# Rebalancing chunk splitting, held shared-FFN units and routing work across the engines

A Trainium2 kernel in raw Bass, reviewed for correctness before it was run.

## The reference

~~~python
import numpy as np
import jax
import jax.numpy as jnp
def _softmax(x, axis=-1):
    return jax.nn.softmax(x, axis=axis)
def _gelu(x):
    return jax.nn.gelu(x, approximate=True)
def _silu(x):
    return jax.nn.silu(x)
def _sigmoid(x):
    return jax.nn.sigmoid(x)
def _layernorm(x, axis=-1, eps=1e-05):
    m = jnp.mean(x, axis=axis, keepdims=True)
    v = jnp.var(x, axis=axis, keepdims=True)
    return (x - m) / jnp.sqrt(v + eps)
def _scatter_add(tgt, idx, src, axis=0):
    return tgt.at[idx].add(src)
def _segment_sum(src, seg, n):
    return jax.ops.segment_sum(src, seg, n)
kernel_name = 'mk_flamingo_gated_d1_seqx_r4_712323'
def setup_inputs(seed: int=0):
    np.random.seed(seed)
    _w = jnp.asarray
    def _rec_inputs():
        import jax
        import jax.numpy as jnp
        _rk = jax.random.key(seed)
        x = -0.000125 + 0.9999 * jax.random.normal(jax.random.fold_in(_rk, 1), (2, 1024, 256), jnp.float32)
        _lenS = 1024 - jax.random.randint(jax.random.fold_in(_rk, 7), (2,), 0, max(1, 1024 // 4) + 1, jnp.int32)
        _lenS2 = 77 - jax.random.randint(jax.random.fold_in(_rk, 8), (2,), 0, max(1, 77 // 4) + 1, jnp.int32)
        _ctx_1024P = jax.random.normal(jax.random.fold_in(_rk, 11), (2, 16, 256), jnp.float32)
        _ctx_1024c = jax.random.dirichlet(jax.random.fold_in(_rk, 511), 0.3 * jnp.ones((16,), jnp.float32), (2, 77))
        _ctx_1024t = jnp.einsum('bsk,bkd->bsd', _ctx_1024c, _ctx_1024P)
        _ctx_1024t = _ctx_1024t * jax.lax.rsqrt(jnp.mean(jnp.square(_ctx_1024t)) + 1e-12) * 0.953939
        ctx_1024 = -1.52775e-05 + 0.999936 * (_ctx_1024t + 0.3 * jax.random.normal(jax.random.fold_in(_rk, 611), (2, 77, 256), jnp.float32))
        _validS = jnp.arange(1024)[None, :] < _lenS[:, None]
        _validS2 = jnp.arange(77)[None, :] < _lenS2[:, None]
        _causal = jnp.tril(jnp.ones((1024, 1024), dtype=bool))
        mask_BxS2_bk0 = jnp.logical_not(jnp.broadcast_to(_validS2[:, :], (2, 77)))
        _g = jax.random.normal(jax.random.fold_in(_rk, 9001), (2, 1), jnp.float32)
        _g = jnp.sign(_g) * jnp.maximum(jnp.abs(_g), 1.0) + (_g == 0) * 1.0
        g_xattn = _g[0]
        g_ffn = _g[1]
        return (x, ctx_1024, mask_BxS2_bk0, g_xattn, g_ffn)
    x, ctx_1024, mask_BxS2_bk0, g_xattn, g_ffn = _rec_inputs()
    def _L0_xattn_setup():
        import jax, jax.numpy as jnp
        import numpy as np
        B, L1, L2, H = (16, 512, 512, 256)
        key = jax.random.key(seed)
        kx, ky, km, kw, kb = jax.random.split(key, 5)
        x = jax.random.normal(kx, (B, L1, H), dtype=jnp.float32)
        y = jax.random.normal(ky, (B, L2, H), dtype=jnp.float32)
        y_mask = jax.random.randint(km, (B, L2), 0, 8) == 0
        stdv = 1.0 / np.sqrt(H)
        W = jax.random.uniform(kw, (H, H), minval=-stdv, maxval=stdv, dtype=jnp.float32)
        b = jax.random.uniform(kb, (H,), minval=-stdv, maxval=stdv, dtype=jnp.float32)
        return {'x': x, 'y': y, 'y_mask': y_mask, 'W': W, 'b': b}
    _L0_xattn_all = _L0_xattn_setup()
    _L0_xattn_in = {k: v for k, v in _L0_xattn_all.items() if k in ('W', 'b')}
    del _L0_xattn_all
    def _L0_ffn_setup():
        import jax, jax.numpy as jnp
        import numpy as np
        E = 8
        TOPK = 2
        H = 256
        I = 256
        ISH = I * 2
        B, S = (2, 256)
        key = jax.random.key(seed)
        ks = jax.random.split(key, 7)
        s = 0.02
        return {'hidden_states': jax.random.normal(ks[0], (B, S, H), jnp.float32), 'w_router': jax.random.normal(ks[1], (H, E), jnp.float32) * s, 'fc1_w': jax.random.normal(ks[2], (E, H, 2 * I), jnp.float32) * s, 'fc2_w': jax.random.normal(ks[3], (E, I, H), jnp.float32) * s, 'gate_w': jax.random.normal(ks[4], (H, ISH), jnp.float32) * s, 'up_w': jax.random.normal(ks[5], (H, ISH), jnp.float32) * s, 'down_w': jax.random.normal(ks[6], (ISH, H), jnp.float32) * s}
    _L0_ffn_all = _L0_ffn_setup()
    _L0_ffn_in = {k: v for k, v in _L0_ffn_all.items() if k in ('w_router', 'fc1_w', 'fc2_w', 'gate_w', 'up_w', 'down_w')}
    del _L0_ffn_all
    return {'x': x, 'ctx_1024': ctx_1024, 'mask_BxS2_bk0': mask_BxS2_bk0, 'g_xattn': g_xattn, 'g_ffn': g_ffn, 'L0_xattn_W': _L0_xattn_in['W'], 'L0_xattn_b': _L0_xattn_in['b'], 'L0_ffn_w_router': _L0_ffn_in['w_router'], 'L0_ffn_fc1_w': _L0_ffn_in['fc1_w'], 'L0_ffn_fc2_w': _L0_ffn_in['fc2_w'], 'L0_ffn_gate_w': _L0_ffn_in['gate_w'], 'L0_ffn_up_w': _L0_ffn_in['up_w'], 'L0_ffn_down_w': _L0_ffn_in['down_w']}
def reference(x, ctx_1024, mask_BxS2_bk0, g_xattn, g_ffn, L0_xattn_W, L0_xattn_b, L0_ffn_w_router, L0_ffn_fc1_w, L0_ffn_fc2_w, L0_ffn_gate_w, L0_ffn_up_w, L0_ffn_down_w):
    import jax
    import jax.numpy as jnp
    def _L0_xattn_ref(x, y, y_mask, W, b):
        import jax, jax.numpy as jnp
        import numpy as np
        B, L1, L2, H = (16, 512, 512, 256)
        x_proj = jax.nn.relu(jnp.einsum('bih,oh->bio', x, W) + b)
        y_proj = jax.nn.relu(jnp.einsum('bjh,oh->bjo', y, W) + b)
        scores = jnp.einsum('bih,bjh->bij', x_proj, y_proj)
        scores = jnp.where(y_mask[:, None, :], -jnp.inf, scores)
        alpha = jax.nn.softmax(scores, axis=-1)
        matched_seq = jnp.einsum('bij,bjh->bih', alpha, y)
        return matched_seq
    def _L0_ffn_ref(hidden_states, w_router, fc1_w, fc2_w, gate_w, up_w, down_w):
        import jax, jax.numpy as jnp
        import numpy as np
        E = 8
        TOPK = 2
        H = 256
        I = 256
        ISH = I * 2
        B, S = (2, 256)
        orig_shape = hidden_states.shape
        x = hidden_states.reshape(-1, orig_shape[-1])
        logits = x @ w_router
        top_logits, top_idx = jax.lax.top_k(logits, TOPK)
        scores = jax.nn.softmax(top_logits, axis=-1)
        flat_idx = top_idx.reshape(-1)
        sorted_idx = jnp.argsort(flat_idx)
        permuted = x[sorted_idx // TOPK]
        eid = flat_idx[sorted_idx]
        out_perm = jnp.zeros((permuted.shape[0], orig_shape[-1]), x.dtype)
        for e in range(E):
            m = (eid == e).astype(x.dtype)[:, None]
            h1 = permuted * m @ fc1_w[e]
            proj, gate = jnp.split(h1, 2, axis=-1)
            out_perm = out_perm + jax.nn.silu(proj) * gate @ fc2_w[e]
        unperm = jnp.zeros_like(out_perm).at[sorted_idx].set(out_perm)
        moe_out = (unperm.reshape(-1, TOPK, orig_shape[-1]) * scores[:, :, None]).sum(axis=1)
        moe_out = moe_out.reshape(orig_shape)
        shared = jax.nn.silu(hidden_states @ gate_w) * (hidden_states @ up_w) @ down_w
        return moe_out + shared
    x = x + jnp.tanh(g_xattn[0]) * _L0_xattn_ref(_layernorm(x, axis=-1), ctx_1024, mask_BxS2_bk0, L0_xattn_W, L0_xattn_b)
    x = x + jnp.tanh(g_ffn[0]) * _L0_ffn_ref(_layernorm(x, axis=-1), L0_ffn_w_router, L0_ffn_fc1_w, L0_ffn_fc2_w, L0_ffn_gate_w, L0_ffn_up_w, L0_ffn_down_w)
    return x
_drawn_inputs = setup_inputs
def setup_inputs(seed=0):
    import zlib
    import numpy as np
    out = dict(_drawn_inputs(seed))
    spreads = {}
    factors = {'L0_ffn_w_router': 7.616,
     'L0_ffn_fc1_w': 6.574,
     'L0_ffn_fc2_w': 6.602,
     'L0_ffn_gate_w': 3.303,
     'L0_ffn_up_w': 3.307,
     'L0_ffn_down_w': 3.268}
    for name, (base, spread) in spreads.items():
        noise = np.random.default_rng([zlib.crc32(name.encode()), seed]).standard_normal(out[name].shape)
        drawn = base * np.exp(spread * noise) if base else spread * noise
        out[name] = jnp.asarray(drawn.astype(out[name].dtype))
    for name, factor in factors.items():
        out[name] = (out[name] * factor).astype(out[name].dtype)
    return out
~~~

## The kernel before

This version passed the check below.

Parts that the change does not touch are left out, as marked.

~~~python
import concourse.bass as bass
from concourse import mybir
from contextlib import ExitStack
F32 = mybir.dt.float32
F32R = mybir.dt.float32r
BF16 = mybir.dt.bfloat16
I32 = mybir.dt.int32
U8 = mybir.dt.uint8
ALU = mybir.AluOpType
ACT = mybir.ActivationFunctionType
X = mybir.AxisListType.X
P = 128
B, S, D = 2, 1024, 256
J = 77
E, I = 8, 256
F = 512
TOK = B * S
NT = TOK // P
TB = S // P
NG = 8
GT = NT // NG
GN = GT * P
K = D // P
FC = F // P
NS = 4
SN = TOK // NS
ST = SN // P
UNITS = NS * FC
REGION = TOK + P
PAD_ROW = E * REGION
ROW = D + 4
N_TILES = (2 * TOK + E * (P - 1)) // P
NOWHERE = 1.0e6
BIG = 1.0e30
EPS = 1e-5
SCH = 6
WCH = 3 * E
CHUNKS = SCH + WCH
SLOTS = 4
LOADS = 8
SMALL = 2 + K + K * E
NH = 2
HT = NT // NH
IN_A = 7
HELD = 2
U0 = UNITS - HELD
MID = tuple(IN_A + 2 * i for i in range(5))
LAST = tuple(range(CHUNKS - 3, CHUNKS))
LATER = {3: 1, 4: 1, 5: 1, 6: 1, 7: 1, 8: 1, 9: 2, 10: 2, 11: 2, 12: 3}
ORDER = list(range(SCH + 8)) + list(range(SCH + 12, CHUNKS)) + list(range(SCH + 8, SCH + 12))
def build(nc, x, ctx_t, ctx_in, mask, small, W_t, chunks, out):
    rows = nc.dram_tensor("rows", [PAD_ROW + P, ROW], F32).ap()
    parts = nc.dram_tensor("parts", [2 * TOK, D], F32).ap()
    x_v = x.rearrange("b (p t) d -> b p t d", t=TB)
    out_v = out.rearrange("b (p t) d -> b p t d", t=TB)
    parts_v = parts.rearrange("(k g p t) d -> k g p t d", k=2, g=NS, t=ST)
    with ExitStack() as ctx:
        here = [16640]
        def at_byte(name, shape, dt, byte):
            return nc.alloc_sbuf_tensor_at(name, shape, dt, offset=byte)
        def sb(name, shape, dt=F32):
# ... lines 62 to 68 left out
        def sem(name):
            return ctx.enter_context(nc.semaphore(name))
# ... lines 71 to 167 left out
        t_w = sb("t_w", [P, N_TILES], I32)
        t_off = sb("t_off", [P, N_TILES], I32)
        t_offf = sb("t_offf", [P, N_TILES])
        dst_tmp = sb("dst_tmp", [P, N_TILES])
        dst = sb("dst", [P, N_TILES], I32)
        w_t = sb("w_t", [P, N_TILES])
        pad_rows = sb("pad_rows", [P, ROW])
        assert here[0] <= 229376, here[0]
        bank = [ctx.enter_context(nc.psum_tensor(f"bank{i}", [P, 512], F32)) for i in range(8)]
        GU = ((bank[0], bank[1]), (bank[2], bank[3]))
        BD = ((bank[4], bank[7]), (bank[5], bank[6]), (bank[4], bank[7]), (bank[5], bank[6]))
        BP = (bank[1], bank[7])
        M_H, M_Y, M_A, M_X = (bank[2], bank[3]), (bank[4], bank[7]), bank[1], bank[0]
        names = """const_i const_c const_r const_m stats1 mean1 var_first pre1 rstd1 xn_first xn_ready yp_ps yp_r tanh_g tg_half mask_b wr_h wr_l
            xt_ps xt_h xt_l wt_h wt_l y_h y_l xp_ps xp sc_ps sc_in sc_max sc_exp eT_ps eT_h eT_l mt_ps s_inv resid stats2 mean2 pre2 pow2 rstd2 h_ready
            hT_ps ht_h ht_l lg_ps lg_read rt picked rank_ps placed wts low_expert w_sign w_tanh fields slots t_expm scattered pads tb tiles_known
            chunk_h chunk_lp chunk_lv gate_ps up_ps sil prod act_h act_l dn_ps dn_added
            xT_ps xT_h xT_l h1_ps m_sil m_prod aT_ps aT_h aT_l y2_ps y_sb dst_t dst_f w_f
            low_added done last_ps outs""".split()
        s = {n: sem(n) for n in names}
        x_in = [sem(f"x_in{g}") for g in range(NG)]
        small_in, wt_in, yT_in, y_in, mask_in = (sem(n) for n in ("small_in", "wt_in", "yT_in", "y_in", "mask_in"))
        chunk_in = [sem(f"chunk_in{i}") for i in range(CHUNKS // 2)]
        tile_in = [sem(f"tile_in{i}") for i in range(LOADS)]
        part_out = [sem(f"part_out{i}") for i in range(SLOTS)]
        low_in = [sem(f"low_in{g}") for g in range(NS)]
        high_in = [sem(f"high_in{g}") for g in range(NS)]
        def after(eng, name, value):
# ... lines 196 to 212 left out
        def chunks_at(slot_):
            return 1 if 1 <= slot_ <= IN_A else 0
        def cut_lo(eng, i):
            after(eng, "chunk_h", i + 1)
            raw_, hi_, lo_ = chunk_bufs(i)
            eng.tensor_tensor(out=lo_, in0=raw_, in1=hi_.bitcast(F32), op=ALU.subtract)\
                .then_inc(s["chunk_lp" if by_pool(i) else "chunk_lv"], 1)
        block = ctx.enter_context(nc.Block())
        @block.sync
        def _(sp):
# ... lines 223 to 236 left out
            after(sp, "const_r", 6)
            sp.dma_start(rows[PAD_ROW:PAD_ROW + P, :], pad_rows[:]).then_inc(s["pads"], 16)
            after(sp, "tb", 2)
            for e in range(E):
                c = sp.value_load(cnti[0:1, 0, e:e + 1], min_val=0, max_val=TOK)
                sp.dma_start(rows[bass.ds(c + e * REGION, P), :], pad_rows[:]).then_inc(s["pads"], 16)
            after(sp, "pads", 16 * (E + 1))
            after(sp, "scattered", 16 * 2 * NT)
            after(sp, "tiles_known", 3)
            for t in range(N_TILES):
                after(sp, "xT_ps", t - LOADS + 1)
                after(sp, "w_f", t - LOADS + 1)
                off = sp.value_load(t_off[0:1, t:t + 1], min_val=0, max_val=PAD_ROW)
                sp.dma_start(hrows[:, t % LOADS, :], rows[bass.ds(off, P), :]).then_inc(tile_in[t % LOADS], 16)
            for part, landed, buf in ((0, low_in, low_buf), (1, high_in, high_buf)):
                least = (TOK if part == 0 else 2 * TOK) // P // SLOTS
# ... lines 253 to 263 left out
            after(sp, "dn_added", TOK // P)
            sp.dma_start(out_v[B - 1, :, TB - 2:TB, :], acc[:, NT - 2:NT, :]).then_inc(s["outs"], 16)
            for p in range(SLOTS):
                sp.wait_ge(part_out[p], 16 * ((N_TILES + SLOTS - 1 - p) // SLOTS))
            after(sp, "outs", 16 * (NS + 1))
        @block.gpsimd
        def _(pool):
# ... lines 271 to 276 left out
            pre = {"1": 0, "2": 0}
            def rstd(which, sl, ve, mv, nm, rs):
                n = sl.stop - sl.start
                pool.tensor_scalar(ve[:, sl], mv[:, sl, 1], EPS, None, ALU.add).then_inc(s["pre" + which], 1)
                pool.tensor_scalar(nm[:, sl], mv[:, sl, 0], -1.0, None, ALU.mult).then_inc(s["pre" + which], 1)
                pre[which] += 2
                pool.wait_ge(s["pre" + which], pre[which])
                return pool.tensor_tensor(out=rs[:, sl], in0=ve[:, sl], in1=half[:, 0:n], op=ALU.pow)
            def rstd_first(g0, g1):
                pool.wait_ge(s["mean1"], g1)
                rstd("1", slice(GT * g0, GT * g1), ve1, mv1, nm1, rs1).then_inc(s["rstd1"], g1 - g0)
            def norm_first(g):
                after(pool, "rstd1", g + 1)
                after(pool, "xt_ps", g - 1)
                for j in range(GT):
                    i = GT * g + j
                    pool.tensor_scalar(xn[g % 2][:, j, :], acc[:, i, :], nm1[:, i:i + 1], rs1[:, i:i + 1],
                                       ALU.add, ALU.mult).then_inc(s["xn_ready"], 1)
            def rstd_second(g):
                pool.wait_ge(s["mean2"], g + 1)
                sl = slice(GT * g, GT * g + GT)
                rstd("2", sl, ve2, mv2, nm2, rs2).then_inc(s["pow2"], 1)
                pool.wait_ge(s["pow2"], g + 1)
                pool.tensor_tensor(out=nb2[:, sl], in0=nm2[:, sl], in1=rs2[:, sl], op=ALU.mult).then_inc(s["rstd2"], 1)
            after(pool, "var_first", 1)
            pool.tensor_tensor(out=rs1[:, 0:GT], in0=ve1[:, 0:GT], in1=half[:, 0:GT], op=ALU.pow).then_inc(s["rstd1"], 1)
            rstd_first(1, 2)
            pool.memset(ones[:], 1.0).then_inc(s["const_c"], 1)
            norm_first(1)
            rstd_first(2, 3)
            def constants():
                pool.wait_ge(s["const_c"], 1)
                pool.affine_select(out=before[:], in_=ones[:], compare_op=ALU.is_gt, fill=0.0, base=0,
                                   pattern=[[1, P]], channel_multiplier=-1).then_inc(s["const_c"], 1)
                for t_, step_, n_, base_, by_row in ((e_m8, 1, E, -E, 0), (e_reg, REGION, E, 0, 0),
                                                     (tix, 1, N_TILES, 0, 0), (e9, 1, E + 1, 0, 0),
                                                     (down3, -1, SLOTS, SLOTS - 1, 0)):
                    pool.iota(t_[:], pattern=[[step_, n_]], base=base_, channel_multiplier=by_row,
                              allow_small_or_imprecise_dtypes=True).then_inc(s["const_c"], 1)
                pool.iota(hrows[:, :, D].rearrange("p (g t) -> p g t", g=NS), pattern=[[SN, NS], [1, ST]], base=0,
                          channel_multiplier=ST, allow_small_or_imprecise_dtypes=True).then_inc(s["const_r"], 1)
                pool.memset(pad_rows[:, 0:D], 0.0).then_inc(s["const_r"], 1)
                pool.memset(pad_rows[:, D:D + 1], NOWHERE).then_inc(s["const_r"], 1)
                pool.memset(pad_rows[:, D + 1:ROW], 0.0).then_inc(s["const_r"], 3)
            def weight_fields(h):
                sl = slice(HT * h, HT * h + HT)
                after(pool, "tg_half", 2)
                after(pool, "w_tanh", h + 1)
                pool.tensor_scalar(hrows[:, sl, D + 2], wsm[:, 3, sl], tgh[:, 0:1], tgh[:, 0:1], ALU.mult, ALU.add)\
                    .then_inc(s["fields"], 1)
                pool.tensor_scalar(hrows[:, sl, D + 3], wsm[:, 3, sl], tgh[:, 1:2], None, ALU.mult)\
                    .then_inc(s["fields"], 1)
            def scatter(h, n0, n1):
                if n0 == 0:
                    after(pool, "h_ready", HT * (h + 1))
                    after(pool, "fields", 2 * (h + 1))
                    after(pool, "low_expert", h + 1)
                    after(pool, "const_r", 6)
                    after(pool, "slots", h + 1)
                for n in range(n0, n1):
                    k, i = n % 2, n // 2
                    pool.indirect_dma_start(
                        out=rows, out_offset=bass.IndirectOffsetOnAxis(ap=slot[:, h, k, i:i + 1], axis=0),
                        in_=hrows[:, HT * h + i, :], in_offset=None, bounds_check=PAD_ROW - 1, oob_is_err=False,
                    ).then_inc(s["scattered"], 16)
            done = 0
            for t in range(NG):
                if t + 2 < NG:
                    norm_first(t + 2)
                if 0 <= t - 2:
                    rstd_second(t - 2)
                if t + 3 < NG:
                    rstd_first(t + 3, t + 4)
                if t == 0:
                    constants()
                for i in range(done, done + chunks_at(t - 1)):
                    cut_lo(pool, i)
                done += chunks_at(t - 1)
            for i in range(done, IN_A):
                cut_lo(pool, i)
            weight_fields(0)
            scatter(0, 0, 1)
            rstd_second(NG - 2)
            scatter(0, 1, 3)
            rstd_second(NG - 1)
            scatter(0, 3, 8)
            cut_lo(pool, MID[0])
            scatter(0, 8, 12)
            cut_lo(pool, MID[1])
            scatter(0, 12, 2 * HT)
            cut_lo(pool, MID[2])
            weight_fields(1)
            scatter(1, 0, 6)
            cut_lo(pool, MID[3])
            scatter(1, 6, 11)
            cut_lo(pool, MID[4])
            scatter(1, 11, 2 * HT)
            for i in LAST:
                cut_lo(pool, i)
            for t in range(N_TILES):
                after(pool, "dst_f", t + 1)
                after(pool, "y_sb", t + 1)
                pool.indirect_dma_start(
                    out=parts, out_offset=bass.IndirectOffsetOnAxis(ap=dst[:, t:t + 1], axis=0),
                    in_=y_out[:, t % SLOTS, :], in_offset=None, bounds_check=2 * TOK - 1, oob_is_err=False,
                ).then_inc(part_out[t % SLOTS], 16)
        @block.scalar
        def _(a):
            a.dma_start(acc[P // 2:P, 0:GT, :], x_v[0, P // 2:P, 0:GT, :]).then_inc(x_in[0], 16)
            a.dma_start(wt[:], W_t).then_inc(wt_in, 16)
            a.dma_start(yT[:], ctx_t).then_inc(yT_in, 16)
            a.dma_start(y_raw[:], ctx_in).then_inc(y_in, 16)
            def hi(out_, in_, name):
                return a.activation(out_, in_, ACT.Identity).then_inc(s[name], 1)
            def cut_hi(i):
                a.wait_ge(chunk_in[i // 2], 16)
                if i == IN_A:
                    after(a, "mt_ps", NG)
                if i == CHUNKS - 4:
                    after(a, "tiles_known", 3)
                hi(chunk_bufs(i)[1], chunk_bufs(i)[0], "chunk_h")
            a.wait_ge(small_in, 16)
            a.activation(tg[:], sm[:, 0:2], ACT.Tanh).then_inc(s["tanh_g"], 1)
            hi(wr[:, :, 0:E], wr_raw, "wr_h")
            a.wait_ge(wt_in, 16)
            hi(wt_hi[:], wt[:], "wt_h")
            def cut_context():
                a.wait_ge(y_in, 16)
                after(a, "tanh_g", 1)
# ... lines 406 to 427 left out
            def copy_eT(g):
                after(a, "eT_ps", g + 1)
                after(a, "mt_ps", g - 1)
                hi(eT_hi[g % 2][:], bank[3][0:J, 0:GN], "eT_h")
            def norm_second(g):
                after(a, "rstd2", g + 1)
                for j in range(GT):
                    i = GT * g + j
                    a.activation(hrows[:, i, 0:D], acc[:, i, :], ACT.Identity, bias=nb2[:, i:i + 1],
                                 scale=rs2[:, i:i + 1]).then_inc(s["h_ready"], 1)
            def turn_h(g):
                after(a, "hT_ps", g + 1)
                hi(ht_hi[:, :, g * GN:(g + 1) * GN], bank[5][:].rearrange("p (k n) -> p k n", k=K), "ht_h")
            def silu(n):
                after(a, "gate_ps", n + 1)
                after(a, "act_l", n - 1)
                a.activation(act[:, n % 2, :], GU[n % 2][0][:], ACT.Silu).then_inc(s["sil"], 1)
            def silu_hi(n):
                after(a, "prod", n + 1)
                after(a, "dn_ps", n - 1)
                hi(act_hi[:, n % 2, :], act[:, n % 2, :], "act_h")
            def weight_tanh(h):
                sl = slice(HT * h, HT * h + HT)
                after(a, "wts", 3 * (h + 1))
                a.activation(wsm[:, 3, sl], wsm[:, 2, sl], ACT.Tanh).then_inc(s["w_tanh"], 1)
            done = 0
            copy_xt(0)
# ... lines 455 to 470 left out
                if 4 <= t:
                    norm_second(t - 3)
                for i in range(done, done + chunks_at(t)):
                    cut_hi(i)
                done += chunks_at(t)
            norm_second(NG - 3)
            softmax_exp(NG - 1)
            turn_h(NG - 4)
            copy_eT(NG - 1)
            weight_tanh(0)
            silu(0)
            turn_h(NG - 3)
            norm_second(NG - 2)
            silu(1)
            silu_hi(0)
            turn_h(NG - 2)
            silu_hi(1)
            norm_second(NG - 1)
            silu(2)
            turn_h(NG - 1)
            silu_hi(2)
            i = IN_A
            for n in range(3, U0 - 1):
                if n == 5:
                    weight_tanh(1)
                silu(n)
                more = 3 if n < 6 else 2
                for j in range(i, i + more):
                    cut_hi(j)
                i += more
                silu_hi(n)
            def m_x(t, p):
                after(a, "xT_ps", t + 1)
                after(a, "h1_ps", t - 1)
                hi(m_xt_hi[:, p, :], M_X[:, 0:D], "xT_h")
            def m_silu(t, p):
                after(a, "h1_ps", t + 1)
                after(a, "aT_ps", t - 1)
                a.activation(act[:, p, 0:I], M_H[p][:, 0:I], ACT.Silu).then_inc(s["m_sil"], 1)
            def m_a(t, p):
                after(a, "aT_ps", t + 1)
# ... lines 512 to 546 left out
            after(a, "dn_added", TOK // P - 2)
            a.dma_start(out_v[B - 1, :, TB - ST:TB - 2, :], acc[:, NT - ST:NT - 2, :]).then_inc(s["outs"], 16)
        @block.vector
        def _(v):
            TT, TS, STT = v.tensor_tensor, v.tensor_scalar, v.scalar_tensor_tensor
            def lo(out_, in_, hi_, name):
                return TT(out_, in_, hi_.bitcast(F32), ALU.subtract).then_inc(s[name], 1)
            def stats_first(g):
                v.wait_ge(x_in[g], 16 if g else 32)
                for j in range(GT):
                    v.bn_stats(st1[:, GT * g + j, :], acc[:, GT * g + j, :]).then_inc(s["stats1"], 1)
# ... lines 558 to 561 left out
            def softmax_in(g):
                after(v, "sc_ps", g + 1)
                after(v, "eT_ps", g - 1)
                TT(s_in[g % 2][:], bank[2][:, 0:GT * J].rearrange("p (t j) -> p t j", t=GT),
                   bc_mid(mbias[:, batch_of(g), :], GT), ALU.add).then_inc(s["sc_in"], 1)
                after(v, "sc_in", g + 1)
                v.tensor_reduce(s_max[:, GT * g:GT * g + GT], s_in[g % 2][:], X, ALU.max, negate=True)\
# ... lines 569 to 573 left out
            def residual(g):
                after(v, "mt_ps", g + 1)
                after(v, "s_inv", g + 1)
                for j in range(GT):
                    i = GT * g + j
                    STT(out=acc[:, i, :], in0=bank[4][:, j * D:j * D + D], scalar=s_inv[:, i:i + 1], in1=acc[:, i, :],
                        op0=ALU.mult, op1=ALU.add).then_inc(s["resid"], 1)
            def stats_second(g):
                for j in range(GT):
# ... lines 583 to 585 left out
                for j in range(GT):
                    ins = v.bn_aggr(mv2[:, GT * g + j, :], st2[:, GT * g + j, :])
                ins.then_inc(s["mean2"], 1)
            def turn_x(g):
                after(v, "xt_h", g + 1)
                lo(xt_lo[g % 2][:].rearrange("p k n -> p (k n)"), bank[0][:],
                   xt_hi[g % 2][:].rearrange("p k n -> p (k n)"), "xt_l")
            def turn_e(g):
                after(v, "eT_h", g + 1)
                lo(eT_lo[g % 2][:], bank[3][0:J, 0:GN], eT_hi[g % 2][:], "eT_l")
            def turn_h(g):
                after(v, "ht_h", g + 1)
                sl = slice(g * GN, (g + 1) * GN)
                lo(ht_lo[:, :, sl], bank[5][:].rearrange("p (k n) -> p k n", k=K), ht_hi[:, :, sl], "ht_l")
            def product(n):
                after(v, "sil", n + 1)
                after(v, "up_ps", n + 1)
# ... lines 603 to 607 left out
            def add_down(g):
                after(v, "dn_ps", FC * g + FC if g < NS - 1 else 0)
                for j in range(ST):
# ... lines 611 to 613 left out
                    STT(out=acc[:, i, :], in0=BD[g][j // 2][:, (j % 2) * D:(j % 2) * D + D], scalar=tg[:, 1:2],
                        in1=acc[:, i, :], op0=ALU.mult, op1=ALU.add).then_inc(s["dn_added"], 1)
            stats_first(0)
            v.wait_ge(s["mean1"], 1)
            TS(ve1[:, 0:GT], mv1[:, 0:GT, 1], EPS, None, ALU.add).then_inc(s["var_first"], 1)
            stats_first(1)
            v.wait_ge(s["rstd1"], 1)
# ... lines 621 to 627 left out
            v.wait_ge(mask_in, 16)
            TS(mbias[:], mrow[:], -BIG, None, ALU.mult).then_inc(s["mask_b"], 1)
            after(v, "wr_h", 1)
            lo(wr[:, :, E:2 * E], wr_raw, wr[:, :, 0:E], "wr_l")
            after(v, "tanh_g", 1)
            TS(tgh[:, 0:1], tg[:, 1:2], 0.5, None, ALU.mult).then_inc(s["tg_half"], 1)
            TS(tgh[:, 1:2], tg[:, 1:2], -1.0 / TOK, None, ALU.mult).then_inc(s["tg_half"], 1)
            stats_first(3)
            n = {"rt": 0, "tb": 0}
            def then(ins, name="rt"):
                ins.then_inc(s[name], 1)
                n[name] += 1
                v.wait_ge(s[name], n[name])
            def read_logits(h):
                after(v, "lg_ps", (NG // NH) * (h + 1))
                lp = bank[6][:, HT * h * 2 * E:HT * (h + 1) * 2 * E].rearrange("p (t e) -> p t e", e=2 * E)
                v.tensor_copy(lgx[:], lp).then_inc(s["lg_read"], 1)
            def top(h, k):
                sl = slice(HT * h, HT * h + HT)
# ... lines 647 to 655 left out
            def second_choice(h):
                sl = slice(HT * h, HT * h + HT)
                then(STT(out=lg[:], in0=oh[:, 0], scalar=-BIG, in1=lg[:], op0=ALU.mult, op1=ALU.add))
                top(h, 1)
                TT(pick[:, sl, :], oh[:, 0], oh[:, 1], ALU.add).then_inc(s["picked"], 1)
            def weigh(h):
                sl = slice(HT * h, HT * h + HT)
                after(v, "picked", h + 1)
                TT(wsm[:, 0, sl], idx[:, 0, sl], idx[:, 1, sl], ALU.is_lt).then_inc(s["wts"], 1)
                TT(wsm[:, 1, sl], mx[:, 0, sl], mx[:, 1, sl], ALU.subtract).then_inc(s["wts"], 1)
                TT(hrows[:, sl, D + 1], idx[:, 0, sl], idx[:, 1, sl], ALU.min).then_inc(s["low_expert"], 1)
                after(v, "wts", 3 * h + 2)
                STT(out=wsm[:, 2, sl], in0=wsm[:, 0, sl], scalar=-0.5, in1=wsm[:, 1, sl], op0=ALU.add, op1=ALU.mult)\
                    .then_inc(s["wts"], 1)
            def slots(h, ps):
                after(v, "rank_ps", h + 1)
                rk = ps[:, 0:HT * E].rearrange("p (t e) -> p t e", e=E)
                TT(place[:], rk, bc_mid(e_reg[:], HT), ALU.add).then_inc(s["placed"], 1)
                after(v, "placed", h + 1)
                then(TT(q[:].rearrange("p k t e -> p k (t e)"), oh[:].rearrange("p k t e -> p k (t e)"),
                        bc_mid(place[:].rearrange("p t e -> p (t e)"), 2), ALU.mult))
                then(v.tensor_reduce(slotf[:], q[:], X, ALU.add))
                v.tensor_copy(slot[:, h], slotf[:]).then_inc(s["slots"], 1)
            def cut_later(u):
                mine = [i for i in range(IN_A, CHUNKS) if i not in MID + LAST]
# ... lines 681 to 707 left out
                if t == NG - 1:
                    first_choice(0)
                turn_e(t - 1)
                if 3 <= t < NG - 1:
                    turn_x(t + 1)
                if t == 3:
                    stats_first(6)
                if t == 4:
                    stats_first(7)
            softmax_in(NG - 1)
            second_choice(0)
            weigh(0)
            residual(NG - 2)
            turn_h(NG - 4)
            turn_e(NG - 1)
            slots(0, bank[7])
            turn_h(NG - 3)
            stats_second(NG - 2)
            softmax_out(NG - 1)
            product(0)
            residual(NG - 1)
            stats_second(NG - 1)
            product_lo(0)
            product(1)
            turn_h(NG - 2)
            product_lo(1)
            product(2)
            turn_h(NG - 1)
            product_lo(2)
            read_logits(1)
            first_choice(1)
            product(3)
            second_choice(1)
            product_lo(3)
            cut_later(3)
            weigh(1)
            product(4)
            cut_later(4)
            slots(1, bank[5])
            v.tensor_copy(cnt[:], bank[5][:, HT * E:(HT + 1) * E]).then_inc(s["tb"], 1)
            product_lo(4)
            product(5)
            add_down(0)
            cut_later(5)
            product_lo(5)
            n["tb"] = 1
            v.wait_ge(s["tb"], 1)
            then(v.tensor_copy(cnti[:, 0, :], cnt[:]), "tb")
            then(TS(cnti[:, 1, :], cnt[:], float(P - 1), None, ALU.add), "tb")
            then(TS(cnti[:, 2, :], cnti[:, 1, :], 7, None, ALU.arith_shift_right), "tb")
            then(v.tensor_copy(cum[:, 0, :], cnti[:, 2, :]), "tb")
            product(6)
            for i, d in enumerate((1, 2, 4)):
                v.tensor_copy(cum[:, i + 1, 0:d], cum[:, i, 0:d]).then_inc(s["tb"], 1)
                n["tb"] += 1
                then(TT(cum[:, i + 1, d:E], cum[:, i, d:E], cum[:, i, 0:E - d], ALU.add), "tb")
            for k in range(2):
                TS(turns_f[:, k, :], down3[:], cum[:, 3, E - 2 + k:E - 1 + k], None, ALU.add).then_inc(s["tb"], 1)
            n["tb"] += 2
            product_lo(6)
            cut_later(6)
            v.wait_ge(s["tb"], n["tb"])
            then(v.tensor_copy(turns_i[:], turns_f[:]), "tb")
            TS(turns_n[:], turns_i[:], 2, 4, ALU.arith_shift_right, ALU.logical_shift_left).then_inc(s["tiles_known"], 1)
            then(TT(cmp9[:, :, 0:E], bc_mid(cum[:, 3, :], N_TILES), bc_last(tix[:], E), ALU.is_le), "tb")
            then(v.tensor_reduce(t_exp[:], cmp9[:, :, 0:E], X, ALU.add), "tb")
            TS(t_w[:], t_exp[:], float(E - 1), None, ALU.min).then_inc(s["tiles_known"], 1)
            TS(t_expm[:], t_exp[:], -float(E), None, ALU.add).then_inc(s["t_expm"], 1)
            then(TT(cum[:, 4, :], cum[:, 3, :], cum[:, 0, :], ALU.subtract), "tb")
            product(7)
            then(STT(out=cum[:, 2, :], in0=cum[:, 4, :], scalar=-float(P), in1=e_reg[:], op0=ALU.mult, op1=ALU.add), "tb")
            v.memset(cmp9b[:, :, E], float(PAD_ROW)).then_inc(s["tb"], 1)
            n["tb"] += 1
            then(STT(out=cmp9b[:, :, 0:E], in0=bc_last(tix[:], E), scalar=float(P), in1=bc_mid(cum[:, 2, :], N_TILES),
# ... lines 782 to 786 left out
            then(v.tensor_reduce(t_offf[:], cmp9b[:], X, ALU.add), "tb")
            v.tensor_copy(t_off[:], t_offf[:]).then_inc(s["tiles_known"], 1)
            for u in range(8, U0 - 1):
                product(u)
# ... lines 791 to 797 left out
            def m_dst(t):
# ... lines 799 to 801 left out
                TS(dst_tmp[:, t:t + 1], hrows[:, i, D + 1:D + 2], t_expm[:, t:t + 1], float(TOK),
                   ALU.not_equal, ALU.mult).then_inc(s["dst_t"], 1)
                after(v, "dst_t", t + 1)
                TT(dst[:, t:t + 1], dst_tmp[:, t:t + 1], hrows[:, i, D:D + 1], ALU.add).then_inc(s["dst_f"], 1)
                STT(out=w_t[:, t:t + 1], in0=dst_tmp[:, t:t + 1], scalar=hrows[:, i, D + 3:D + 4],
                    in1=hrows[:, i, D + 2:D + 3], op0=ALU.mult, op1=ALU.add).then_inc(s["w_f"], 1)
            def m_prod(t, p):
                after(v, "m_sil", t + 1)
                TT(act[:, p, 0:I], act[:, p, 0:I], M_H[p][:, I:2 * I], ALU.mult).then_inc(s["m_prod"], 1)
            def m_a(t, p):
                after(v, "aT_h", t + 1)
# ... lines 813 to 832 left out
            m_a(N_TILES - 1, (N_TILES - 1) % 2)
            def add_low(g):
                sl = slice(ST * g, ST * g + ST)
                v.wait_ge(low_in[g], 16)
                after(v, "dn_added", ST * min(g + 1, NS - 1))
                TT(acc[:, sl, :], acc[:, sl, :], low_buf[:, sl, :], ALU.add).then_inc(s["low_added"], 1)
            def add_high(g):
                sl = slice(ST * g, ST * g + ST)
                v.wait_ge(high_in[g], 16)
                after(v, "low_added", g + 1)
                TT(acc[:, sl, :], acc[:, sl, :], high_buf[:, sl, :], ALU.add).then_inc(s["done"], 1)
            add_low(0)
            add_low(1)
            product(U0)
            add_low(2)
            product_lo(U0)
            add_high(0)
            product(U0 + 1)
            add_low(3)
            product_lo(U0 + 1)
            add_high(1)
            add_high(2)
            add_high(3)
            after(v, "done", NS)
            add_down(NS - 1)
        @block.tensor
        def _(pe):
            both = lambda h, l, *ix: (h[ix], l[ix])
            full_ = slice(None)
            def mm3(ps, lhs, rhs, n, first=True, last=True, lone=True):
                i, total, ins = 0, 3 * n, None
                for k in range(n):
                    (lh, ll), (rh, rl) = lhs(k), rhs(k)
                    for a, b in ((lh, rh), (lh, rl), (ll, rh)):
                        ins = pe.matmul(ps, a, b, start=first and i == 0, stop=last and i == total - 1,
# ... lines 868 to 916 left out
            def matched(g):
# ... lines 918 to 925 left out
                ins.then_inc(s["mt_ps"], 1)
            def turn_h(g):
                after(pe, "h_ready", GT * (g + 1))
                after(pe, "yp_r", K)
                after(pe, "ht_l", g)
                for k in range(K):
                    for j in range(GT):
                        ins = pe.transpose(bank[5][:, k * GN + j * P:k * GN + j * P + P],
                                           hrows[:, GT * g + j, k * P:(k + 1) * P], ident[:])
                ins.then_inc(s["hT_ps"], 1)
            def router(g):
                after(pe, "ht_l", g + 1)
                for j in range(GT):
                    i = GT * g + j
                    at_ = i * 2 * E
                    for k in range(K):
                        pe.matmul(bank[6][:, at_:at_ + 2 * E], ht_hi[:, k, i * P:(i + 1) * P], wr[:, k, :],
                                  start=k == 0, stop=False, skip_group_check=True)
                        ins = pe.matmul(bank[6][:, at_:at_ + E], ht_lo[:, k, i * P:(i + 1) * P], wr[:, k, 0:E],
                                        start=False, stop=k == K - 1, skip_group_check=True)
                ins.then_inc(s["lg_ps"], 1)
            def rank_in_tile(h, ps):
                here_ = HT * h
# ... lines 949 to 964 left out
            def gate(n):
# ... lines 966 to 968 left out
                shared_in(GU[n % 2][0], n, 0, "gate_ps")
            def up(n):
                shared_in(GU[n % 2][1], n, 2, "up_ps")
            def gate_up(n):
                gate(n)
                up(n)
            def gate_up_down(n, m):
# ... lines 976 to 994 left out
                if n == 5:
                    ins.then_inc(s["rank_ps"], 1)
                after(pe, "act_l", m + 1)
                down_may_write(e, b)
# ... lines 999 to 1011 left out
            def down_may_write(g, f):
                if f == 0 and g == 1:
                    after(pe, "tb", 1)
                elif f == 0:
                    after(pe, "dn_added", ST * (g - 1))
            def down(n):
                g, f = n // FC, n % FC
                after(pe, "chunk_lp", SCH)
# ... lines 1020 to 1060 left out
            turn_e(NG - 1)
            after(pe, "lg_read", 1)
            after(pe, "const_c", 2)
            rank_first(bank[7])
            gate(1)
            router(NG - 4)
            turn_h(NG - 3)
            after(pe, "eT_l", NG)
            up(1)
            router(NG - 3)
            matched(NG - 1)
            gate(2)
            turn_h(NG - 2)
            up(2)
            after(pe, "resid", NT)
            after(pe, "placed", 1)
            down(0)
            router(NG - 2)
            turn_h(NG - 1)
            down(1)
            router(NG - 1)
            gate_up(3)
            for n in range(4, U0 - 1):
                gate_up_down(n, n - 2)
            def m_turn_x(t, p):
                i = t % LOADS
                pe.wait_ge(tile_in[i], 16 * (t // LOADS + 1))
                after(pe, "xT_l", t)
                for k in range(K):
                    ins = pe.transpose(M_X[:, k * P:(k + 1) * P], hrows[:, i, k * P:(k + 1) * P], ident[:])
                ins.then_inc(s["xT_ps"], 1)
            def expert_of(t):
                return nc.values_load(t_w[0:1, bass.ds(t, 1)], engines=(mybir.EngineType.PE,), min_val=0,
                                      max_val=E - 1, skip_runtime_bounds_check_because="t_w is held to 0..E-1")
# ... lines 1095 to 1141 left out
                m_down(t - 2, p, e[t - 2])
                if t + 1 < N_TILES:
                    e.append(expert_of(t + 1))
                    m_up(t + 1, 1 - p, e[t + 1])
            m_turn_a(N_TILES - 1, (N_TILES - 1) % 2)
            for t in (N_TILES - 2, N_TILES - 1):
                m_down(t, t % 2, e[t])
            after(pe, "aT_l", N_TILES)
            gate_up(U0)
            after(pe, "m_prod", N_TILES)
            gate_up(U0 + 1)
            down(U0)
            down(U0 + 1)
def kernel(**inputs):
    import numpy as _np
    import concourse.bacc as _bacc
    from concourse import mybir as _mybir
    from concourse.bass_utils import run_bass_kernel_spmd as _run
    get = lambda name: _np.ascontiguousarray(inputs[name])
    nc = _bacc.Bacc("TRN2", target_bir_lowering=False, num_devices=1)
    ctx = get("ctx_1024")
    by_part = lambda a: a.reshape(a.shape[0] // P, P, -1).transpose(1, 0, 2)
    small = _np.concatenate([
        _np.broadcast_to(get("g_xattn").reshape(1, 1), (P, 1)), _np.broadcast_to(get("g_ffn").reshape(1, 1), (P, 1)),
        get("L0_xattn_b").reshape(K, P).T, by_part(get("L0_ffn_w_router")).reshape(P, K * E)], axis=1)
    up = lambda a: a.reshape(-1, P, 512)
# ... lines 1168 to 1180 left out
    args = [nc.dram_tensor(name, a.shape, _mybir.dt.from_np(a.dtype), kind="ExternalInput").ap()
            for name, a in arrays.items()]
    args.append(nc.dram_tensor("out_0", (2, 1024, 256), _mybir.dt.float32, kind="ExternalOutput").ap())
# ... lines 1184 to 1187 left out
~~~

## The change

The change moves one more weight chunk into the attention phase (`IN_A = 8`) and holds three shared-FFN units instead of two for the end (`HELD = 3`). The hi/lo cuts are redistributed over Pool, Scalar and Vector, and the MoE PSUM banks are swapped to suit the new parity of the last unit. The last two second-norm groups share one Pool step, and the second half's weight fields move to Vector, so that scatters start earlier and the engines wait less.

~~~diff
--- before.py
+++ after.py
@@ -40,14 +40,14 @@
 LOADS = 8
 SMALL = 2 + K + K * E
 NH = 2
 HT = NT // NH
-IN_A = 7
-HELD = 2
+IN_A = 8
+HELD = 3
 U0 = UNITS - HELD
-MID = tuple(IN_A + 2 * i for i in range(5))
+MID = tuple(IN_A + 2 * i for i in range(4))
 LAST = tuple(range(CHUNKS - 3, CHUNKS))
-LATER = {3: 1, 4: 1, 5: 1, 6: 1, 7: 1, 8: 1, 9: 2, 10: 2, 11: 2, 12: 3}
+LATER = {3: 1, 4: 2, 5: 1, 6: 2, 7: 2, 8: 2, 9: 2, 10: 2, 11: 1}
 ORDER = list(range(SCH + 8)) + list(range(SCH + 12, CHUNKS)) + list(range(SCH + 8, SCH + 12))
 def build(nc, x, ctx_t, ctx_in, mask, small, W_t, chunks, out):
     rows = nc.dram_tensor("rows", [PAD_ROW + P, ROW], F32).ap()
     parts = nc.dram_tensor("parts", [2 * TOK, D], F32).ap()
@@ -176,12 +176,12 @@
         bank = [ctx.enter_context(nc.psum_tensor(f"bank{i}", [P, 512], F32)) for i in range(8)]
         GU = ((bank[0], bank[1]), (bank[2], bank[3]))
         BD = ((bank[4], bank[7]), (bank[5], bank[6]), (bank[4], bank[7]), (bank[5], bank[6]))
         BP = (bank[1], bank[7])
-        M_H, M_Y, M_A, M_X = (bank[2], bank[3]), (bank[4], bank[7]), bank[1], bank[0]
+        M_H, M_Y, M_A, M_X = (bank[0], bank[1]), (bank[4], bank[7]), bank[3], bank[2]
         names = """const_i const_c const_r const_m stats1 mean1 var_first pre1 rstd1 xn_first xn_ready yp_ps yp_r tanh_g tg_half mask_b wr_h wr_l
             xt_ps xt_h xt_l wt_h wt_l y_h y_l xp_ps xp sc_ps sc_in sc_max sc_exp eT_ps eT_h eT_l mt_ps s_inv resid stats2 mean2 pre2 pow2 rstd2 h_ready
-            hT_ps ht_h ht_l lg_ps lg_read rt picked rank_ps placed wts low_expert w_sign w_tanh fields slots t_expm scattered pads tb tiles_known
+            hT_ps ht_h ht_l lg_ps lg_read rt picked rank_ps placed wts low_expert w_sign w_tanh fields fields_last slots t_expm scattered pads tb tiles_known
             chunk_h chunk_lp chunk_lv gate_ps up_ps sil prod act_h act_l dn_ps dn_added
             xT_ps xT_h xT_l h1_ps m_sil m_prod aT_ps aT_h aT_l y2_ps y_sb dst_t dst_f w_f
             low_added done last_ps outs""".split()
         s = {n: sem(n) for n in names}
@@ -291,14 +291,14 @@
                 for j in range(GT):
                     i = GT * g + j
                     pool.tensor_scalar(xn[g % 2][:, j, :], acc[:, i, :], nm1[:, i:i + 1], rs1[:, i:i + 1],
                                        ALU.add, ALU.mult).then_inc(s["xn_ready"], 1)
-            def rstd_second(g):
-                pool.wait_ge(s["mean2"], g + 1)
-                sl = slice(GT * g, GT * g + GT)
-                rstd("2", sl, ve2, mv2, nm2, rs2).then_inc(s["pow2"], 1)
-                pool.wait_ge(s["pow2"], g + 1)
-                pool.tensor_tensor(out=nb2[:, sl], in0=nm2[:, sl], in1=rs2[:, sl], op=ALU.mult).then_inc(s["rstd2"], 1)
+            def rstd_second(g, m=1):
+                pool.wait_ge(s["mean2"], g + m)
+                sl = slice(GT * g, GT * (g + m))
+                rstd("2", sl, ve2, mv2, nm2, rs2).then_inc(s["pow2"], m)
+                pool.wait_ge(s["pow2"], g + m)
+                pool.tensor_tensor(out=nb2[:, sl], in0=nm2[:, sl], in1=rs2[:, sl], op=ALU.mult).then_inc(s["rstd2"], m)
             after(pool, "var_first", 1)
             pool.tensor_tensor(out=rs1[:, 0:GT], in0=ve1[:, 0:GT], in1=half[:, 0:GT], op=ALU.pow).then_inc(s["rstd1"], 1)
             rstd_first(1, 2)
             pool.memset(ones[:], 1.0).then_inc(s["const_c"], 1)
@@ -317,20 +317,21 @@
                           channel_multiplier=ST, allow_small_or_imprecise_dtypes=True).then_inc(s["const_r"], 1)
                 pool.memset(pad_rows[:, 0:D], 0.0).then_inc(s["const_r"], 1)
                 pool.memset(pad_rows[:, D:D + 1], NOWHERE).then_inc(s["const_r"], 1)
                 pool.memset(pad_rows[:, D + 1:ROW], 0.0).then_inc(s["const_r"], 3)
-            def weight_fields(h):
-                sl = slice(HT * h, HT * h + HT)
+            def weight_fields_first():
+                sl = slice(0, HT)
                 after(pool, "tg_half", 2)
-                after(pool, "w_tanh", h + 1)
+                after(pool, "w_tanh", 1)
                 pool.tensor_scalar(hrows[:, sl, D + 2], wsm[:, 3, sl], tgh[:, 0:1], tgh[:, 0:1], ALU.mult, ALU.add)\
                     .then_inc(s["fields"], 1)
                 pool.tensor_scalar(hrows[:, sl, D + 3], wsm[:, 3, sl], tgh[:, 1:2], None, ALU.mult)\
                     .then_inc(s["fields"], 1)
             def scatter(h, n0, n1):
                 if n0 == 0:
                     after(pool, "h_ready", HT * (h + 1))
-                    after(pool, "fields", 2 * (h + 1))
+                    after(pool, "fields", 2)
+                    after(pool, "fields_last", 2 * h)
                     after(pool, "low_expert", h + 1)
                     after(pool, "const_r", 6)
                     after(pool, "slots", h + 1)
                 for n in range(n0, n1):
@@ -353,24 +354,20 @@
                     cut_lo(pool, i)
                 done += chunks_at(t - 1)
             for i in range(done, IN_A):
                 cut_lo(pool, i)
-            weight_fields(0)
-            scatter(0, 0, 1)
-            rstd_second(NG - 2)
-            scatter(0, 1, 3)
-            rstd_second(NG - 1)
-            scatter(0, 3, 8)
+            weight_fields_first()
+            scatter(0, 0, 3)
+            rstd_second(NG - 2, 2)
+            scatter(0, 3, 9)
             cut_lo(pool, MID[0])
-            scatter(0, 8, 12)
+            scatter(0, 9, 15)
             cut_lo(pool, MID[1])
-            scatter(0, 12, 2 * HT)
+            scatter(0, 15, 2 * HT)
+            scatter(1, 0, 5)
             cut_lo(pool, MID[2])
-            weight_fields(1)
-            scatter(1, 0, 6)
+            scatter(1, 5, 11)
             cut_lo(pool, MID[3])
-            scatter(1, 6, 11)
-            cut_lo(pool, MID[4])
             scatter(1, 11, 2 * HT)
             for i in LAST:
                 cut_lo(pool, i)
             for t in range(N_TILES):
@@ -389,9 +386,9 @@
             def hi(out_, in_, name):
                 return a.activation(out_, in_, ACT.Identity).then_inc(s[name], 1)
             def cut_hi(i):
                 a.wait_ge(chunk_in[i // 2], 16)
-                if i == IN_A:
+                if i == SCH + 6:
                     after(a, "mt_ps", NG)
                 if i == CHUNKS - 4:
                     after(a, "tiles_known", 3)
                 hi(chunk_bufs(i)[1], chunk_bufs(i)[0], "chunk_h")
@@ -479,23 +476,26 @@
             copy_eT(NG - 1)
             weight_tanh(0)
             silu(0)
             turn_h(NG - 3)
-            norm_second(NG - 2)
+            for i in range(IN_A, IN_A + 2):
+                cut_hi(i)
             silu(1)
             silu_hi(0)
+            silu_hi(1)
+            cut_hi(IN_A + 2)
+            norm_second(NG - 2)
+            silu(2)
+            norm_second(NG - 1)
             turn_h(NG - 2)
-            silu_hi(1)
-            norm_second(NG - 1)
-            silu(2)
+            silu_hi(2)
             turn_h(NG - 1)
-            silu_hi(2)
-            i = IN_A
+            i = IN_A + 3
             for n in range(3, U0 - 1):
                 if n == 5:
                     weight_tanh(1)
                 silu(n)
-                more = 3 if n < 6 else 2
+                more = min(3 if n < 5 else 2, CHUNKS - i)
                 for j in range(i, i + more):
                     cut_hi(j)
                 i += more
                 silu_hi(n)
@@ -716,38 +716,46 @@
                     stats_first(7)
             softmax_in(NG - 1)
             second_choice(0)
             weigh(0)
+            turn_h(NG - 4)
+            slots(0, bank[7])
             residual(NG - 2)
-            turn_h(NG - 4)
             turn_e(NG - 1)
-            slots(0, bank[7])
             turn_h(NG - 3)
             stats_second(NG - 2)
             softmax_out(NG - 1)
             product(0)
             residual(NG - 1)
             stats_second(NG - 1)
             product_lo(0)
             product(1)
-            turn_h(NG - 2)
             product_lo(1)
             product(2)
+            turn_h(NG - 2)
+            product_lo(2)
             turn_h(NG - 1)
-            product_lo(2)
+            def weight_fields_last():
+                sl = slice(HT, NT)
+                after(v, "w_tanh", NH)
+                TS(hrows[:, sl, D + 2], wsm[:, 3, sl], tgh[:, 0:1], tgh[:, 0:1], ALU.mult, ALU.add)\
+                    .then_inc(s["fields_last"], 1)
+                TS(hrows[:, sl, D + 3], wsm[:, 3, sl], tgh[:, 1:2], None, ALU.mult).then_inc(s["fields_last"], 1)
+            after(v, "tg_half", 2)
+            product(3)
             read_logits(1)
             first_choice(1)
-            product(3)
+            product_lo(3)
             second_choice(1)
-            product_lo(3)
             cut_later(3)
             weigh(1)
             product(4)
             cut_later(4)
             slots(1, bank[5])
             v.tensor_copy(cnt[:], bank[5][:, HT * E:(HT + 1) * E]).then_inc(s["tb"], 1)
             product_lo(4)
             product(5)
+            weight_fields_last()
             add_down(0)
             cut_later(5)
             product_lo(5)
             n["tb"] = 1
@@ -842,17 +850,19 @@
                 after(v, "low_added", g + 1)
                 TT(acc[:, sl, :], acc[:, sl, :], high_buf[:, sl, :], ALU.add).then_inc(s["done"], 1)
             add_low(0)
             add_low(1)
+            add_low(2)
             product(U0)
-            add_low(2)
+            add_low(3)
             product_lo(U0)
+            product(U0 + 1)
             add_high(0)
-            product(U0 + 1)
-            add_low(3)
             product_lo(U0 + 1)
             add_high(1)
+            product(U0 + 2)
             add_high(2)
+            product_lo(U0 + 2)
             add_high(3)
             after(v, "done", NS)
             add_down(NS - 1)
         @block.tensor
@@ -1069,18 +1079,19 @@
             up(1)
             router(NG - 3)
             matched(NG - 1)
             gate(2)
-            turn_h(NG - 2)
             up(2)
             after(pe, "resid", NT)
             after(pe, "placed", 1)
             down(0)
+            turn_h(NG - 2)
+            down(1)
+            gate(3)
             router(NG - 2)
             turn_h(NG - 1)
-            down(1)
+            up(3)
             router(NG - 1)
-            gate_up(3)
             for n in range(4, U0 - 1):
                 gate_up_down(n, n - 2)
             def m_turn_x(t, p):
                 i = t % LOADS
@@ -1150,9 +1161,11 @@
             gate_up(U0)
             after(pe, "m_prod", N_TILES)
             gate_up(U0 + 1)
             down(U0)
+            gate_up(U0 + 2)
             down(U0 + 1)
+            down(U0 + 2)
 def kernel(**inputs):
     import numpy as _np
     import concourse.bacc as _bacc
     from concourse import mybir as _mybir
~~~

## The check

The check is the build for the chip, then a run in the instruction-level simulator with its race detector on. The run must end, and the outputs must be finite and agree with the reference within bounds. The ways it can end:

A. it passes
B. a data race: two accesses to the same memory (SBUF, PSUM or DRAM) that nothing orders, a PSUM bank conflict among them
C. a semaphore race: a wait that different increments can meet, or an increment or clear that is not ordered with a wait and can change what the wait sees
D. deadlock or hang: instructions wait on each other for ever, whether the build finds the cycle, the simulator stops, or the run times out
E. NaN or inf turns up in an output or on the way
F. wrong values: finite, but they differ from the reference by more than the check allows
G. a read of memory that was never written or still holds another tile's data, or an access out of bounds
H. the build refuses the kernel: no space, an operand or instruction that the hardware rules do not allow, or a check of the builder such as low-precision accumulation
I. the chip stops the program with an error

## The review, before the run

**Chunk accounting (least trusted).** There are `CHUNKS` = 6 + 24 = 30 chunks.
- Lo cuts balance. Pool takes 0..7, `MID` = 8, 10, 12, 14 and `LAST` = 27..29. Vector's `mine` has 22 − 4 − 3 = 15 entries, and the new `LATER` sums to 15.
- Hi cuts are all on Scalar. After the phase loop come `range(IN_A, IN_A + 2)` = 8, 9, then `cut_hi(IN_A + 2)` = 10. The n loop starts at 11 and runs n = 3..11, cutting 3+3+2+2+2+2+2+2+1 = 19, up to chunk 29.
- Chunks 0..7 must therefore come from the phase loop, through `range(done, done + chunks_at(t))`, with `chunks_at` giving 1 for `1 <= slot_ <= IN_A`.

The loop's upper bound is not shown, but its body fixes it. It holds `if 4 <= t: norm_second(t - 3)`, and the first statement after the loop is `norm_second(NG - 3)` = `norm_second(5)`. So the last t is 7; t = 8 would run group 5 twice. Slots 1..7 give seven chunks, 0..6. That equalled the old `IN_A`. With 8, slot 8 is never visited and nothing runs `cut_hi(7)`. Pool has a catch-up, `for i in range(done, IN_A)`; Scalar has none.

Consequences:
- `chunk_h` ends at 29. `cut_lo` waits `after(eng, "chunk_h", i + 1)`, so Pool's `cut_lo(pool, 29)` in `LAST` waits for 30 for ever. Pool then never reaches the `parts` scatters. `part_out`, Sync's final waits and the low/high loads cannot complete.
- Earlier, `cut_lo(pool, 7)` passes its wait for 8 once chunk 8 is cut, and subtracts a hi buffer that no cut wrote. If those bytes were never written, the simulator supplies NaN there; if they are overlaid on a dead buffer, the data is stale. A checker that stops at that read would report it before the hang.

**Raw staging ring.** At n = 3 Scalar cuts 11, 12, 13 before `silu_hi(3)`. Vector's first cut, chunk 9, follows `product_lo(3)`, which needs `silu_hi(3)`. With only two pairs of raw buffers, the load of pair 6 would wait on pair 4 and close a cycle. Three pairs avoid it. The depth is not shown.

**Held units.** PE and Vector gain explicit `U0 + 2` calls. Scalar's held-unit code is not visible and not in the diff; it must iterate to `UNITS`, or `sil` stalls there too.

**`mt_ps` wait.** It moves from `IN_A` to `SCH + 6`, so chunks 7..11 may be written before the last `matched`. This is safe only if their buffers avoid attention storage, which is not visible.

**PSUM.** The last main unit is now 12, using `GU[0]` = banks 0 and 1. `M_H` moves there, and `M_X` and `M_A` take banks 2 and 3. At the tail `gate_up(U0)` uses banks 2/3 after `aT_l`, and `gate_up(U0 + 1)` uses 0/1 after `m_prod`: consistent. Group 3's down sums stay in banks 5 and 6, apart from `M_Y`.

**`act` parity.** Unit 12 now shares `act[:, 0]` with `m_silu(0, 0)`. This needs `product_lo(12)` ordered first, but that code is not shown.

**`rstd_second(6, 2)`.** It waits for `mean2` 8. `pow2` and `rstd2` go from 6 to 8, matching the readers. `half[:, 0:4]` needs a tensor at least four columns wide.

**Fields.** `weight_fields_last` waits `w_tanh` 2, issued at n = 5 before `silu(5)`. `fields_last` reaches 2, and `scatter(1, ...)` waits for 2. The columns are disjoint from the `0:D` that PE reads. Safe.

**Reordering.** Early `slots(0, bank[7])` needs `rank_ps` 1. PE's visible path to `rank_first` needs neither `residual(6)` nor Vector's `turn_e(7)`. `down(0)` still waits `resid` and `placed`. Safe.

**Numerics.** The arithmetic is unchanged apart from the uncut chunk.

Chances: A 6%, B 6%, C 1%, D 58%, E 11%, F 3%, G 11%, H 3%, I 1%.

Forecast: D.

## The result

The version read memory that it had not written, or went out of bounds.

~~~text
RuntimeError: Attempt to read data for sbuf tensor ew_hi_49 (id: 6) accessed memory that's uninitialized
~~~

## The repair

A later version passed the same check. Against the failing version:

~~~diff
--- before.py
+++ after.py
@@ -467,18 +467,19 @@
                     copy_xt(t + 1)
                 if 4 <= t:
                     norm_second(t - 3)
                 for i in range(done, done + chunks_at(t)):
                     cut_hi(i)
                 done += chunks_at(t)
             norm_second(NG - 3)
             softmax_exp(NG - 1)
             turn_h(NG - 4)
+            cut_hi(IN_A - 1)
             copy_eT(NG - 1)
             weight_tanh(0)
             silu(0)
             turn_h(NG - 3)
             for i in range(IN_A, IN_A + 2):
                 cut_hi(i)
             silu(1)
             silu_hi(0)
             silu_hi(1)
~~~

## Why

**The fault.** Raising `IN_A` from 7 to 8 hands one more chunk to the attention phase. Scalar's code for that phase has no trip that cuts it.

`chunks_at(slot_)` returns `1 if 1 <= slot_ <= IN_A else 0`. Scalar's phase loop runs `for i in range(done, done + chunks_at(t))`. The loop header is among the lines left out. The body holds `if 4 <= t: norm_second(t - 3)`, and `norm_second(NG - 3)` follows the loop, so the last t is 7. Slots 1 to 7 give seven cuts, chunks 0 to 6, which equals the old `IN_A` exactly.

The code after the loop starts at `range(IN_A, IN_A + 2)`, chunks 8 and 9, then 10, then `i = IN_A + 3`. No call ran `cut_hi(7)`.

Pool does ask for chunk 7's low part. Its loop uses `chunks_at(t - 1)`, so over t = 0 to 7 it cuts chunks 0 to 5. The catch-up `for i in range(done, IN_A): cut_lo(pool, i)` then takes 6 and 7.

**How the message comes about.**
- `cut_lo` waits `after(eng, "chunk_h", i + 1)`, so chunk 7 waits for 8.
- The phase loop leaves `chunk_h` at 7. Scalar's next cut is chunk 8, which raises it to 8.
- The wait counts cuts, not chunk numbers, so it passes. Pool then reads `hi_.bitcast(F32)` of chunk 7, which nothing has written.
- The simulator stops with "accessed memory that's uninitialized" on `ew_hi_49`. Chunk 7 is past the six shared chunks (`SCH = 6`), which fits an expert-weight name.

**What would have followed (not run).** `chunk_h` stays one behind for every later chunk and ends at 29. `cut_lo(pool, 29)` in `LAST` waits for 30 and would never pass. That place comes after the catch-up in Pool's program, so the read is reported first.

**The repair.** The one added line, `cut_hi(IN_A - 1)`, is the whole repair. It writes chunk 7's high part and adds the missing increment. Scalar's order becomes 0 to 6, 7, 8 and on, so `chunk_h` = i + 1 again means that chunk i is cut, and the total is 30.

It adds no new wait for a load: chunks 6 and 7 both wait on `chunk_in[3]`, which chunk 6 has already passed. This cures the fault; it does not hide the read behind a memset.

**What has nothing to do with it.** The repair leaves all these as they were, and the check passed:
- the swapped PSUM banks in `M_H`, `M_A`, `M_X`;
- `HELD = 3` and the `U0 + 2` calls;
- `rstd_second(NG - 2, 2)`;
- `fields_last`;
- the `mt_ps` guard moved to `SCH + 6`;
- `LATER` and `MID`.

**Not settled.** The message names a tensor, not the reading instruction. Pool's `cut_lo(pool, 7)` is the first reader of chunk 7 found in the printed lines. Whether `ew_hi_49` holds one chunk or several is not shown.

## On a chip

Yes, by the code's own counts: chunk 7's split would be built from whatever bytes lay in its high buffer, and Pool would later wait for `chunk_h` 30 when only 29 increments exist. The Trainium skill's "Debugging Trainium Hangs" lists an unsatisfiable semaphore wait as a cause of hangs, so the likely end is a timeout; no chip run is shown.

## The review in hindsight

The review named the cause but chose another letter. The deciding step was right: it fixed the unseen loop bound from `norm_second(t - 3)` and `norm_second(NG - 3)`, counted seven cuts and concluded that "nothing runs `cut_hi(7)`". It also saw that `cut_lo(pool, 7)` passes its wait once chunk 8 is cut.

The letter went wrong in giving too little weight to a correct remark: "A checker that stops at that read would report it before the hang". That was left as an aside, with D at 58% and G at 11%. Program order settles which event comes first: the catch-up stands before `weight_fields_first()`, while the wait for 30 stands in `LAST`, behind every row scatter.

Whether chunk 7's high buffer shared bytes with another buffer written earlier remained open, since the allocations are left out, but G covers both memory never written and memory that still holds another tile's data. One visible line leaned towards fresh memory: the `mt_ps` guard moved from chunk 7 to `SCH + 6`. The review itself said this is safe only if the buffers of chunks 7 to 11 "avoid attention storage". That is a hint, not proof, but in either case the bad read was to be weighed above the later hang.

The other worries (raw ring depth, `act` parity, the width of `half`, Scalar's held units) were in places the repair did not touch, and the check passed.

## What to carry to other kernels

When a constant that splits work between a loop and the code after it changes, count the items each engine handles, from the first to the last. A catch-up loop on one engine says nothing about the others.
A wait on a running count shows that so many increments have arrived, not that the wanted item is done; a skipped item can let the wait pass on its successor. When one slip causes both a bad read and a later starved wait, work out which is reached first, by program order on one engine and by the waits between engines, before naming the first failure.
